# A change to a kernel

A Trainium2 kernel in raw Bass. Each change is traced through the code before it is run; then its result is given, and at the end why.

## The inputs

From the reference program:

~~~python
kernel_name = 'mk_perceiver_d1_seqx_r4_40e0aa'
~~~

The reference program's inputs, by name, type and shape:

~~~text
x: float32 [64, 32, 512]
ctx_512: float32 [64, 257, 128]
L0_xattn_Wq: float32 [2048, 512]
L0_xattn_w_kc_q: float32 [16, 128, 384]
L0_xattn_w_kc_kv: float32 [16, 128, 128]
L0_xattn_W_qr: float32 [16, 384, 64]
L0_xattn_W_kr: float32 [16, 128, 64]
L0_xattn_Wo: float32 [512, 2048]
L0_attn_basis_q: float32 [64, 512]
L0_attn_phase_q: float32 [512, 64]
L0_attn_amp_q: float32 [512, 64]
L0_attn_basis_k: float32 [64, 512]
L0_attn_phase_k: float32 [512, 64]
L0_attn_amp_k: float32 [512, 64]
L0_attn_basis_v: float32 [64, 512]
L0_attn_phase_v: float32 [512, 64]
L0_attn_amp_v: float32 [512, 64]
L0_attn_basis_o: float32 [64, 512]
L0_attn_phase_o: float32 [512, 64]
L0_attn_amp_o: float32 [512, 64]
L0_ffn_amp_w: float32 [512, 512]
L0_ffn_amp_b: float32 [512]
L0_ffn_ph_w: float32 [512, 512]
L0_ffn_ph_b: float32 [512]
L0_ffn_ent_w: float32 [2, 512, 2048]
L0_ffn_ent_b: float32 [2, 2048]
L0_ffn_ent_pw: float32 [2, 2048, 512]
L0_ffn_ent_pb: float32 [2, 512]
L0_ffn_path_w: float32 [2, 2, 512, 512]
L0_ffn_path_b: float32 [2, 2, 512]
L0_ffn_phase: float32 [2, 2, 512]
L0_ffn_ln3_g: float32 [2, 512]
L0_ffn_ln3_b: float32 [2, 512]
L0_ffn_ln4_g: float32 [2, 512]
L0_ffn_ln4_b: float32 [2, 512]
~~~

## The kernel

This version passes the check below. Parts that the changes do not touch are left out, as marked.

~~~python
from contextlib import ExitStack
import numpy as np
import concourse.bass as bass
from concourse import mybir
ALU = mybir.AluOpType
ACT = mybir.ActivationFunctionType
F32 = mybir.dt.float32
F32R = mybir.dt.float32r
AX_X = mybir.AxisListType.X
P = 128
B, S, D = 64, 32, 512
L, DC = 257, 128
H, K = 16, 128
# ... lines 14 to 115 left out
def query_path(nc, packed, rope_q, x_t, w_vo_dram, q_dram):
    with ExitStack() as ctx:
# ... lines 118 to 139 left out
        TURNS = H // HG
# ... lines 141 to 298 left out
def cross_attention(nc, cache_t, rope_kv, x, q_dram, w_vo_dram, x1, stat, ident):
    with ExitStack() as ctx:
# ... lines 301 to 303 left out
        CH = H // HG
# ... lines 305 to 312 left out
        q = sb("c_q", [P, BT, H * S])
# ... lines 314 to 317 left out
        e_t = sb("c_e_t", [P, 2, 2, H * S])
        e_t_end = sb("c_e_t_end", [1, 2, H * S])
        mixed = pair("c_mixed", [P, H, BT, S])
        w_vo = pair("c_w_vo", [P, H, D])
# ... lines 322 to 335 left out
        out_done, out_free, dve_chained = sem("c_out_done"), sem("c_out_free"), sem("c_dve_chained")
        w_vo_loaded, w_vo_rounded, w_vo_split, mix_rounded = (
            sem(f"c_{n}") for n in ("w_vo_loaded", "w_vo_rounded", "w_vo_split", "mix_rounded"))
        centred, squared, kept = sem("c_centred"), sem("c_squared"), sem("c_kept")
        CHUNKS = B * CH
        block = ctx.enter_context(nc.Block())
        q_in = q_dram.rearrange("b d h s -> b d (h s)")
        @block.sync
        def _(sp):
            sp.dma_start(table[:], rope_kv).then_inc(table_loaded, 16)
            def body(i):
                for u in range(BT):
                    b = BT * i + u
                    if isinstance(i, int):
                        wait(sp, w_vo_split, u)
                        sp.dma_start(w_vo_raw[:], w_vo_dram[:, 4 * u:4 * u + 4]).then_inc(w_vo_loaded, 16)
                    wait(sp, rotated_, b - BT + 1)
                    at = bass.ds(b, 1)
                    sp.dma_start(raw[:, u], cache_t[at].rearrange("b d l -> d (b l)")).then_inc(raw_loaded[u], 16)
                    half = DC // 2
                    for lo, hi in ((0, half), (half, 0)):
                        sp.dma_start(swapped[lo:lo + half, u], cache_t[at, hi:hi + half].rearrange("b d l -> d (b l)")).then_inc(raw_loaded[u], 16)
                    wait(sp, scored, CH * (b - BT + 1))
                    sp.dma_start(q[:, u], q_in[at].rearrange("b d x -> d (b x)")).then_inc(q_loaded[u], 16)
                    if isinstance(i, int) and u == 0:
                        sp.dma_start(x1[:], x.rearrange("(t p) d -> p t d", p=P)).then_inc(x_loaded, 16)
            repeat(sp, TILES, body)
        @block.gpsimd
        def _(pool):
            pool.wait_ge(table_loaded, 16)
            def body(i):
                for u in range(BT):
                    b = BT * i + u
                    pool.wait_ge(raw_loaded[u], 48 * (i + 1))
                    nc.gpsimd.tensor_tensor(part[:, 0], raw[:, u], table[:, 0], ALU.mult).then_inc(pool_chained, 1)
                    nc.gpsimd.tensor_tensor(part[:, 1], swapped[:, u], table[:, 1], ALU.mult).then_inc(pool_chained, 1)
                    pool.wait_ge(pool_chained, 2 * b + 2)
                    wait(pool, scored, CH * (b - BT + 1))
                    wait(pool, kv_turned, b - BT + 1)
                    nc.gpsimd.tensor_tensor(kv_t[:, u], part[:, 0], part[:, 1], ALU.add).then_inc(rotated_, 1)
                    pool.wait_ge(rotated_, b + 1)
            repeat(pool, TILES, body)
        @block.vector
        def _(dve):
            def find_peak(n, j):
                dve.wait_ge(scored, n + 1)
                wait(dve, exped, n - 3)
                nc.vector.tensor_reduce(peak[:, j % 4:j % 4 + 1], sc_ps[:, j % 2, 0:L], AX_X, ALU.max,
                                        negate=True).then_inc(peaked, 1)
            def normalise(n, j):
                k = j % 4
                dve.wait_ge(exped, n + 1)
                nc.vector.reciprocal(inverse[:, k:k + 1], total[:, k:k + 1]).then_inc(dve_chained, 1)
                dve.wait_ge(dve_chained, n + 1)
                nc.vector.tensor_scalar(e[:, k], e[:, k], inverse[:, k:k + 1], None, ALU.mult).then_inc(normed, 1)
            def store_mixed(t, u):
                dve.wait_ge(mix_rounded, BT * t + u + 1)
                low_part(nc, mixed[1][:, :, u], mix_ps[:, u % 2].rearrange("p (h s) -> p h s", h=H), mixed[0][:, :, u]).then_inc(mix_stored, 1)
            def add_out(t):
                dve.wait_ge(out_done, t + 1)
                row = x1[:, bass.ds(t, 1)].rearrange("p t d -> p (t d)")
                nc.vector.scalar_tensor_tensor(row, out_ps[:], 1.0, row, ALU.mult, ALU.add, accum_out=row_sum[:]).then_inc(out_free, 1)
                dve.wait_ge(out_free, t + 2)
                nc.vector.tensor_scalar(neg_mean[:], row_sum[:], -1.0 / D, None, ALU.mult).then_inc(centred, 1)
            def keep_moments(t):
                dve.wait_ge(squared, t + 1)
                nc.vector.tensor_copy(stat[:, 0, bass.ds(t, 1)], neg_mean[:])
                nc.vector.tensor_copy(stat[:, 1, bass.ds(t, 1)], squares[:]).then_inc(kept, 1)
            def body(i):
                first = isinstance(i, int)
                for j in range(STEPS):
                    n = STEPS * i + j
                    find_peak(n, j)
                    if j or not first:
                        normalise(n - 1, j - 1)
                    if j in stores:
                        back, u = stores[j]
                        if not (first and back):
                            store_mixed(i - back, u)
                    if j == 13 and not first:
# ... lines 416 to 422 stand in the diff
            for k in range(H // 4):
                dve.wait_ge(w_vo_rounded, k + 1)
                low_part(nc, w_vo[1][:, 4 * k:4 * k + 4], w_vo_raw[:], w_vo[0][:, 4 * k:4 * k + 4]).then_inc(w_vo_split, 1)
            repeat(dve, TILES, body)
            normalise(CHUNKS - 1, STEPS - 1)
            store_mixed(TILES - 1, BT - 2)
            store_mixed(TILES - 1, BT - 1)
            add_out(TILES - 1)
            keep_moments(TILES - 1)
        @block.scalar
        def _(act):
            def exponential(n, j):
                k = j % 4
                act.wait_ge(peaked, n + 1)
                wait(act, turned, n - 3)
                nc.scalar.activation(e[:, k], sc_ps[:, j % 2, 0:L], ACT.Exp, bias=peak[:, k:k + 1],
                                     accum_out=total[:, k:k + 1]).then_inc(exped, 1)
            def store_turned(n, b, j):
                u, c = (j // CH) % 2, j % CH
                act.wait_ge(turned, n + 1)
                if c == 0:
                    wait(act, mix_done, b - 1)
                nc.scalar.activation(e_t[:, u, :, c * P:(c + 1) * P], et_ps[:, j % 2, 0:2 * P].rearrange("p (k x) -> p k x", k=2), ACT.Copy)
                nc.scalar.activation(e_t_end[:, u, c * P:(c + 1) * P], et_ps[0:1, j % 2, 2 * P:3 * P], ACT.Copy).then_inc(et_stored, 1)
            def square_row(t):
                act.wait_ge(centred, t + 1)
                act.wait_ge(kept, t + 1)
                row = x1[:, bass.ds(t, 1)].rearrange("p t d -> p (t d)")
                nc.scalar.activation(scratch[:], row, ACT.Square, bias=neg_mean[:], accum_out=squares[:]).then_inc(squared, 1)
            def store_kv(b, u):
                act.wait_ge(kv_turned, b + 1)
                wait(act, mix_done, b - BT + 1)
                nc.scalar.activation(kv[:, u], kv_ps[:, 0:2 * P].rearrange("p (k x) -> p k x", k=2), ACT.Copy)
                nc.scalar.activation(kv_end[:, u], kv_ps[0:1, 2 * P:3 * P], ACT.Copy).then_inc(kv_stored, 1)
            def round_mixed(t, u):
                act.wait_ge(mix_done, BT * t + u + 1)
                if u == 0:
                    wait(act, out_done, t)
                nc.scalar.activation(mixed[0][:, :, u], mix_ps[:, u % 2].rearrange("p (h s) -> p h s", h=H), ACT.Copy).then_inc(mix_rounded, 1)
            for k in range(H // 4):
                act.wait_ge(w_vo_loaded, 16 * (k + 1))
                nc.scalar.activation(w_vo[0][:, 4 * k:4 * k + 4], w_vo_raw[:], ACT.Copy).then_inc(w_vo_rounded, 1)
            def body(i):
                first = isinstance(i, int)
                for j in range(STEPS):
                    n, u = STEPS * i + j, j // CH
                    exponential(n, j)
                    if j >= 2 or not first:
                        store_turned(n - 2, BT * i + (j - 2) // CH, (j - 2) % STEPS)
                    if j % CH == 1:
                        store_kv(BT * i + u, u)
                    if j in rounds:
                        back, u = rounds[j]
                        if not (first and back):
# ... lines 477 to 483 stand in the diff
            round_mixed(TILES - 1, BT - 1)
            square_row(TILES - 1)
        @block.tensor
        def _(pe):
            def score(n, b, t, j):
                u, c = j // CH, j % CH
                if c == 0:
                    pe.wait_ge(q_loaded[u], 16 * (t + 1))
                    pe.wait_ge(rotated_, b + 1)
                wait(pe, exped, n - 1)
                nc.tensor.matmul(sc_ps[:, j % 2, 0:L], q[:, u, c * P:(c + 1) * P], kv_t[:, u],
                                 start=True, stop=True).then_inc(scored, 1)
            def turn_kv(b, u):
                pe.wait_ge(rotated_, b + 1)
                wait(pe, kv_stored, b)
                for k in range(2):
                    nc.tensor.transpose(kv_ps[:, k * P:(k + 1) * P], kv_t[:, u, k * P:(k + 1) * P], ident[:])
                nc.tensor.transpose(kv_ps[0:1, 2 * P:3 * P], kv_t[:, u, 2 * P:L], ident[:]).then_inc(kv_turned, 1)
            def turn_weights(n, j):
                pe.wait_ge(normed, n + 1)
                wait(pe, et_stored, n - 1)
                for k in range(2):
                    nc.tensor.transpose(et_ps[:, j % 2, k * P:(k + 1) * P], e[:, j % 4, k * P:(k + 1) * P], ident[:])
                nc.tensor.transpose(et_ps[0:1, j % 2, 2 * P:3 * P], e[:, j % 4, 2 * P:L], ident[:]).then_inc(turned, 1)
            def mix(b, u):
                pe.wait_ge(et_stored, CH * (b + 1))
                pe.wait_ge(kv_stored, b + 1)
                wait(pe, mix_stored, b - 1)
                out = mix_ps[:, u % 2]
                for k in range(2):
                    nc.tensor.matmul(out, kv[:, u, k], e_t[:, u % 2, k], start=k == 0, stop=False)
                nc.tensor.matmul(out, kv_end[:, u], e_t_end[:, u % 2], start=False, stop=True).then_inc(mix_done, 1)
            def project(t, heads):
                if heads[0] == 0:
                    pe.wait_ge(w_vo_split, H // 4)
                    pe.wait_ge(mix_stored, BT * (t + 1))
                    pe.wait_ge(out_free, t + 1)
                for h in heads:
                    last = multiply_parts(nc, out_ps[:], [a[:, h].rearrange("p b s -> p (b s)") for a in mixed],
# ... lines 523 to 529 stand in the diff
                    if not (final and j >= STEPS - 2):
                        ahead = (j + 2) % STEPS
                        t = i + (j + 2) // STEPS
                        score(n + 2, BT * t + ahead // CH, t, ahead)
                    if j % CH == 0:
                        turn_kv(BT * i + u, u)
                    if j in shares and not first:
                        project(i - 1, shares[j])
                    if j % CH == 2 and (j > CH or not first):
                        mix(BT * i + u - 1, (u - 1) % BT)
                    if j or not first:
                        turn_weights(n - 1, (j - 1) % STEPS)
            score(0, 0, 0, 0)
            score(1, 0, 0, 1)
            body(0, first=True)
            with pe.Fori(1, TILES - 1) as i:
                body(i)
            body(TILES - 1, final=True)
            turn_weights(CHUNKS - 1, STEPS - 1)
            mix(B - 1, BT - 1)
            project(TILES - 1, range(H))
def root_deviations(nc, stat, eps, name):
    with nc.semaphore(f"{name}_rooted") as rooted, nc.semaphore(f"{name}_inverted") as inverted, nc.Block() as block:
        @block.scalar
        def _(act):
            nc.scalar.activation(stat[:, 1], stat[:, 1], ACT.Sqrt, bias=eps[:], scale=1.0 / D).then_inc(rooted, 1)
        @block.vector
        def _(dve):
            dve.wait_ge(rooted, 1)
            nc.vector.reciprocal(stat[:, 1], stat[:, 1]).then_inc(inverted, 1)
            dve.wait_ge(inverted, 1)
MAGIC = 1.5 * 2.0 ** 23
TURN_HI = 6.28125
TURN_LO = 2 * PI - TURN_HI
def head_of(hh):
    chunk, k = divmod(hh, HG)
    return 8 * (chunk // 2) + 2 * k + chunk % 2
def holo_weights(nc, amp_nat, phase_nat, basis_t, basis_o, amp_o, phase_o, half_pi, basis, score_w, value_w, out_w):
    with ExitStack() as ctx:
        sb = lambda n, s: ctx.enter_context(nc.sbuf_tensor(n, s, F32))
        sem = lambda n: ctx.enter_context(nc.semaphore(n))
        NAT, OUT = CD * 3 * HARM, D
        amp = sb("h_amp", [P, NAT + OUT])
        phase = sb("h_phase", [P, NAT + OUT])
        turns = sb("h_turns", [P, NAT + OUT])
        bo = sb("h_bo", [P, CD, HARM])
        ps = ctx.enter_context(nc.psum_tensor("h_ps", [P, 8, 512], F32))
        loaded, cleared, stepped, cosined, weighed, multiplied, kept = (
            sem(f"h_{n}") for n in ("loaded", "cleared", "stepped", "cosined", "weighed", "multiplied", "kept"))
        block = ctx.enter_context(nc.Block())
        @block.sync
        def _(sp):
            sp.dma_start(phase[:, 0:NAT], phase_nat.rearrange("p t i -> p (t i)")).then_inc(loaded, 16)
            sp.wait_ge(cleared, 1)
            sp.dma_start(phase[0:HARM, NAT:], phase_o).then_inc(loaded, 16)
            sp.dma_start(amp[:, 0:NAT], amp_nat.rearrange("p t i -> p (t i)")).then_inc(loaded, 16)
            sp.wait_ge(cleared, 2)
            sp.dma_start(amp[0:HARM, NAT:], amp_o).then_inc(loaded, 16)
            sp.dma_start(bo[:], basis_o).then_inc(loaded, 16)
            sp.dma_start(basis[:], basis_t).then_inc(loaded, 16)
            sp.wait_ge(loaded, 96)
        @block.vector
        def _(dve):
            nc.vector.memset(phase[:, NAT:], 0.0).then_inc(cleared, 1)
            nc.vector.memset(amp[:, NAT:], 0.0).then_inc(cleared, 1)
            dve.wait_ge(loaded, 96)
            dve.wait_ge(cleared, 2)
            steps = (
                lambda: nc.vector.tensor_scalar(turns[:], phase[:], 1.0 / (2 * PI), MAGIC, ALU.mult, ALU.add),
                lambda: nc.vector.tensor_scalar(turns[:], turns[:], MAGIC, None, ALU.subtract),
                lambda: nc.vector.scalar_tensor_tensor(phase[:], turns[:], -TURN_HI, phase[:], ALU.mult, ALU.add),
                lambda: nc.vector.scalar_tensor_tensor(phase[:], turns[:], -TURN_LO, phase[:], ALU.mult, ALU.add),
            )
            for n, step in enumerate(steps):
                step().then_inc(stepped, 1)
                dve.wait_ge(stepped, n + 1)
            dve.wait_ge(cosined, 2)
            nc.vector.tensor_tensor(amp[:], amp[:], phase[:], ALU.mult).then_inc(weighed, 1)
            dve.wait_ge(weighed, 1)
            nc.vector.tensor_copy(out_w[:], amp[0:HARM, NAT:])
# ... lines 610 to 1233 left out
def perceiver_block(nc, x, cache_t, packed, rope_q, rope_kv, amp_nat, phase_nat, basis_t, basis_o, amp_o, phase_o,
                    ent_in, ent_out, path, columns, rows, gate_w, gate_b, out):
    q_dram = nc.dram_tensor("carried_queries", (B, DC, H, S), F32, kind="Internal").ap()
    w_vo_dram = nc.dram_tensor("output_weights", (P, H, D), F32, kind="Internal").ap()
# ... lines 1238 to 1276 left out
def kernel(**inputs):
# ... lines 1278 to 1289 left out
    rows = lambda a, c: a.reshape(H, c, P, -1).transpose(0, 2, 1, 3).reshape(H, P, -1)
    w_kr = np.zeros((H, P, P), np.float32)
    w_kr[:, :R] = g["xattn_W_kr"].transpose(0, 2, 1)
    packed = np.concatenate([
        rows(g["xattn_Wq"].reshape(H, K, D).transpose(0, 2, 1), CD),
        rows(g["xattn_w_kc_q"].transpose(0, 2, 1), CQ),
        rows(w_qr, CQ), rows(w_qr2, CQ), w_kr, g["xattn_w_kc_kv"],
        g["xattn_Wo"].T.reshape(H, K, D)], axis=2)
# ... lines 1298 to 1325 left out
~~~

## The check

Each version is built for the chip and then run in the instruction-level simulator with its race detector on. The run must end, and the outputs must be finite and agree with the reference within bounds. A version can fail by a data race, a semaphore race, a deadlock, NaN or inf, wrong values, a read of memory that it has not written, or a refusal by the build. The simulator fills memory that was never written with NaN and refuses most reads of bytes that still belong to an earlier tile.

## Change 1, to the kernel above

~~~diff
--- before.py
+++ after.py
@@ -416,7 +416,7 @@
                         add_out(i - 1)
                     if j == 15 and not first:
                         keep_moments(i - 1)
-            stores = {12: (0, 0), 14: (0, 1), 0: (1, 2), 4: (1, 3)}
+            stores = {12: (0, 0), 14: (0, 1), 2: (1, 2), 6: (1, 3)}
             dve.wait_ge(x_loaded, 16)
             dve.sem_inc(out_free, 1)
             dve.sem_inc(kept, 1)
@@ -477,7 +477,7 @@
                             round_mixed(i - back, u)
                     if j == 14 and not first:
                         square_row(i - 1)
-            rounds = {12: (0, 0), 13: (0, 1), 15: (0, 2), 3: (1, 3)}
+            rounds = {12: (0, 0), 13: (0, 1), 2: (1, 2), 6: (1, 3)}
             repeat(act, TILES, body)
             store_turned(CHUNKS - 2, B - 1, STEPS - 2)
             store_turned(CHUNKS - 1, B - 1, STEPS - 1)
@@ -523,7 +523,7 @@
                                           [w[:, h] for w in w_vo], h == 0, h == H - 1)
                 if heads[-1] == H - 1:
                     last.then_inc(out_done, 1)
-            shares = {5: range(0, 3), 7: range(3, 6), 8: range(6, 9), 9: range(9, 12), 11: range(12, H)}
+            shares = {7: range(0, 4), 8: range(4, 8), 9: range(8, 12), 11: range(12, H)}
             def body(i, first=False, final=False):
                 for j in range(STEPS):
                     n, u = STEPS * i + j, j // CH
~~~

### Trace

1. The hunks.
 - Hunk 1, Vector `stores`: the back-1 stores move from steps 0 and 4 to steps 2 and 6. This touches `mixed[1]`, `mix_ps`, `mix_rounded` and `mix_stored`.
 - Hunk 2, Scalar `rounds`: entry `15: (0, 2)` becomes `2: (1, 2)`, and `3: (1, 3)` becomes `6: (1, 3)`. This touches `mixed[0]`, `mix_ps`, `mix_done` and `mix_rounded`.
 - Hunk 3, Tensor `shares`: projection starts at step 7 with four heads, then takes four at 8, four at 9 and four at 11. This touches `out_ps`, `mixed`, `w_vo` and `out_done`.

2. Constants. `e_t` spans H*S = 512 columns in slices of P = 128, so CH = 4. The stores use u from 0 to 3, so BT = 4. B = 64 then gives STEPS = 16, TILES = 16 and CHUNKS = 256. The body of `repeat` is left out. `first = isinstance(i, int)`, used with "not first", fits an integer trip 0 followed by looped trips.

3. Head coverage: 0-3, 4-7, 8-11 and 12-15 cover all 16 heads once. `h == 0` and `h == H - 1` still start and end the group. The step 7 share begins at head 0, so the three waits remain. The final `project(TILES - 1, range(H))` is unchanged.

4. Does the middle trip deadlock? Take i = 5. Scalar step 2 rounds batch 18 and needs `mix_done` 19; mix(18) is issued at Tensor step 14 of trip 4. That mix waits for `mix_stored` 17, which the Vector store at step 12 gives. Vector step 2 then stores batch 18, waiting for `mix_rounded` 19. Tensor step 2 runs mix(19), which needs `mix_stored` 18, given at Vector step 14 of trip 4, and `et_stored` 80, given at Scalar step 1. Scalar step 6 rounds batch 19 on `mix_done` 20. Vector step 6 stores it, making `mix_stored` 20. Tensor step 7 waits for exactly 20. Before Scalar step 6, `store_turned(84)` needs turn_weights(84), which Tensor issues at step 5, before its wait. No cycle appears.

5. Is a `mix_ps` half overwritten too early? mix(20) at Tensor step 6 reuses half 0 and waits for `mix_stored` 19, the delayed store of batch 18. mix(21) at step 10 reuses half 1 and waits for `mix_stored` 20. Each mix is ordered after the reader of its own half, and `mix_rounded` orders Vector behind Scalar on a half.

6. Is `mixed` overwritten while projection reads it? `round_mixed(5, 0)` at Scalar step 12 waits for `out_done` 5, so project(4), finished at Tensor step 11, precedes it. The later rounds of tile 5 follow on Scalar. Vector waits for the matching `mix_rounded`. `add_out(4)` at Vector step 13 finds its `out_done` too. This holds.

7. First trip: steps 2 and 6 are skipped because `first and back` is true. Steps 12 and 13 round batches 0 and 1, and the stores at 12 and 14 follow. Batch 2 is left to trip 1, step 2. Of `mix_stored`, mix(2) needs only 1. The start is sound.

8. Last trip, i = 15. In-body rounds: step 2 does (14, 2), step 6 does (14, 3), step 12 does (15, 0) and step 13 does (15, 1). By then `mix_rounded` is 4*15 + 2 = 62. Previously step 15 added (15, 2). The Scalar tail has only `round_mixed(TILES - 1, BT - 1)`, which is (15, 3). Who rounds (15, 2)? Nothing does: the diff leaves the tail alone, and no trip 16 exists. The final `mix_rounded` is 63.

9. The tail by value. mix(63) needs `mix_stored` 62, given by store (15, 1), so it runs and `mix_done` reaches 64. Scalar rounds (15, 3), making `mix_rounded` 63. Vector runs `store_mixed(TILES - 1, BT - 2)`, waiting for 15*4 + 3 = 63, which passes on the other batch's increment. It subtracts tile 14's stale `mixed[0][:, :, 2]`, memory that was written and is ordered behind that round, and `mix_stored` becomes 63. Vector then calls `store_mixed(TILES - 1, BT - 1)`, waiting for `mix_rounded` 64. No increment remains.

10. The others: Tensor's `project(15, ...)` waits for `mix_stored` 64 and holds at 63. Scalar's `square_row(15)` waits for `centred` 16, which needs Vector's `add_out(15)`. All three engines stop. The stale split never reaches a comparison, since the run does not end.

11. Forecast: the steady-state schedule is ordered, but the missing round of tile 15, u = 2 leaves `mix_rounded` one short on every schedule. A hang in the cross-attention tail is expected first.

Verdict before the run: it deadlocks (chance of passing: 2 in 100).

### Result

The version deadlocked.

~~~text
DeadlockException: Deadlock detected!
simulate(): machine quiescent with 10 timeline(s) still parked — deadlock:
  The program has branches, so an instruction said to be still to come may never run.
  Core 0: DVE is stuck at I-2823 (TensorTensor, kernel.py:39): c_mix_rounded (Sem160) is 63 and must be >= 64. Everything found on this core that adds to it has run; ACT I-3157 (Activation, kernel.py:461) is the last in program order.
  Core 0: SP is stuck at I-3892 (EventSemaphore): barrier_Pool_Activation_PE_DVE_SP_release (Sem97) is 0 and must be >= 1. PL I-3895 (EventSemaphore) would add 4, but comes 1 instruction after I-3894, where PL is stuck; 6 more instructions would add to it.
  Core 0: PE is stuck at I-3831 (EventSemaphore, just before kernel.py:35): c_mix_stored (Sem153) is 63 and must be >= 64. DVE I-2823 (TensorTensor, kernel.py:39) would add 1, but DVE is stuck at it.
  Core 0: ACT is stuck at I-3159 (EventSemaphore, just before kernel.py:451): c_centred (Sem161) is 15 and must be >= 16. DVE I-2827 (TensorScalarPtr, kernel.py:399) would add 1, but comes 2 instructions after I-2823, where DVE is stuck.
  Core 0:
~~~

## Trying a fix

Steps 8 and 9 name the fault: DVE's c_mix_rounded, 63 against 64, is the missing round of (15, 2). PE's c_mix_stored, 63, and ACT's c_centred, 15, follow from it. The Scalar tail has to supply that round before its last one. The message is cut after "Core 0:".

~~~diff
--- before.py
+++ after.py
@@ -482,4 +482,5 @@
             store_turned(CHUNKS - 2, B - 1, STEPS - 2)
             store_turned(CHUNKS - 1, B - 1, STEPS - 1)
+            round_mixed(TILES - 1, BT - 2)
             round_mixed(TILES - 1, BT - 1)
             square_row(TILES - 1)
~~~

The added call brings `mix_rounded` to 64 in batch order, so wait 63 covers batch 62 and wait 64 covers batch 63. It waits for `mix_done` 63, given by mix(62) at Tensor step 14, which needs nothing from the Scalar tail. mix(63) writes the other `mix_ps` half. The Vector tail already stores both batches. The remaining risk is a race in the moved steady-state schedule that the hang hid; the recounted waits show none. Chance of passing: 93 in 100.

The patched version passed the check.

The pass confirms that the added round ends the hang and that the retimed schedule gives values within bounds in the simulator, though the patched version was not run on a chip. The patch cures the fault and gives up nothing of the change. Putting `15: (0, 2)` back for `2: (1, 2)` would also restore the count, at the price of one line of the change; that was not run. No hunk was tested alone.

## Why change 1 failed

The rule comes from the code and message: where each increment adds 1, as on `mix_rounded`, a wait needs as many increments as it names, so every batch of the last tile needs its round, in a trip or in the tail. Before the change, `15: (0, 2)` rounded u = 2 in its own trip, and the tail owed only u = 3. A chip would hang too, since the Trainium skill's page on debugging hangs lists unsatisfiable semaphore waits as a cause; not run there.

The trace in hindsight. The forecast was right, and for the right cause. Steps 8 and 9 decided it, and step 10 foretold the engines that stopped behind it. In step 9, "subtracts tile 14's stale" rests on the body of `low_part`, which is not printed; the call passes `mixed[0][:, :, u]`, so that it is read there is inferred too. Step 2's reading of `repeat` was inferred from a left-out body. The deadlock alone did not establish that the schedule of change 1 gives right values; the patched version, which keeps all three hunks, passed and supports steps 4 to 7.

To carry over. When a software-pipelined stage moves from its own trip to the next one, check that the tail after the loop runs that stage for the last tile, and count the semaphore's total increments against the tail's highest wait.
